# Spacing and redistribution of the GpSimd row scatters for the last two routing groups

A Trainium2 kernel in raw Bass, reviewed for correctness before it was run.

## The reference

~~~python
import numpy as np
import jax
import jax.numpy as jnp
def _softmax(x, axis=-1):
    return jax.nn.softmax(x, axis=axis)
def _gelu(x):
    return jax.nn.gelu(x, approximate=True)
def _silu(x):
    return jax.nn.silu(x)
def _sigmoid(x):
    return jax.nn.sigmoid(x)
def _layernorm(x, axis=-1, eps=1e-05):
    m = jnp.mean(x, axis=axis, keepdims=True)
    v = jnp.var(x, axis=axis, keepdims=True)
    return (x - m) / jnp.sqrt(v + eps)
def _scatter_add(tgt, idx, src, axis=0):
    return tgt.at[idx].add(src)
def _segment_sum(src, seg, n):
    return jax.ops.segment_sum(src, seg, n)
kernel_name = 'mk_flamingo_gated_d1_seqx_r8_b4b61e'
def setup_inputs(seed: int=0):
    np.random.seed(seed)
    _w = jnp.asarray
    def _rec_inputs():
        import jax
        import jax.numpy as jnp
        _rk = jax.random.key(seed)
        x = 2.818e-05 + 1 * jax.random.normal(jax.random.fold_in(_rk, 1), (16, 128, 128), jnp.float32)
        _lenS = 128 - jax.random.randint(jax.random.fold_in(_rk, 7), (16,), 0, max(1, 128 // 4) + 1, jnp.int32)
        _lenS2 = 128 - jax.random.randint(jax.random.fold_in(_rk, 8), (16,), 0, max(1, 128 // 4) + 1, jnp.int32)
        _ctx_2048P = jax.random.normal(jax.random.fold_in(_rk, 11), (16, 16, 256), jnp.float32)
        _ctx_2048c = jax.random.dirichlet(jax.random.fold_in(_rk, 511), 0.3 * jnp.ones((16,), jnp.float32), (16, 128))
        _ctx_2048t = jnp.einsum('bsk,bkd->bsd', _ctx_2048c, _ctx_2048P)
        _ctx_2048t = _ctx_2048t * jax.lax.rsqrt(jnp.mean(jnp.square(_ctx_2048t)) + 1e-12) * 0.953939
        ctx_2048 = -0.000125008 + 0.999885 * (_ctx_2048t + 0.3 * jax.random.normal(jax.random.fold_in(_rk, 611), (16, 128, 256), jnp.float32))
        _validS = jnp.arange(128)[None, :] < _lenS[:, None]
        _validS2 = jnp.arange(128)[None, :] < _lenS2[:, None]
        _causal = jnp.tril(jnp.ones((128, 128), dtype=bool))
        mask_BxS2_fk1 = jnp.where(jnp.broadcast_to(_validS2[:, :], (16, 128)), 1.0, 0.0).astype(jnp.float32)
        _g = jax.random.normal(jax.random.fold_in(_rk, 9001), (2, 1), jnp.float32)
        _g = jnp.sign(_g) * jnp.maximum(jnp.abs(_g), 1.0) + (_g == 0) * 1.0
        g_xattn = _g[0]
        g_ffn = _g[1]
        return (x, ctx_2048, mask_BxS2_fk1, g_xattn, g_ffn)
    x, ctx_2048, mask_BxS2_fk1, g_xattn, g_ffn = _rec_inputs()
    def _L0_xattn_setup():
        import jax, jax.numpy as jnp
        import numpy as np
        B, S, T = (32, 64, 64)
        SRC_SIZE, TGT_SIZE, OUT_SIZE, NUM_HEAD = (256, 128, 128, 8)
        HEAD_DIM = OUT_SIZE // NUM_HEAD
        key = jax.random.key(seed)
        ks = jax.random.split(key, 12)
        src = jax.random.normal(ks[0], (B, S, SRC_SIZE), dtype=jnp.float32)
        tgt = jax.random.normal(ks[1], (B, T, TGT_SIZE), dtype=jnp.float32)
        src_mask = (jax.random.uniform(ks[2], (B, S)) > 0.3).astype(jnp.float32)
        src_mask = src_mask.at[:, 0].set(1.0)
        tgt_mask = (jax.random.uniform(ks[3], (B, T)) > 0.3).astype(jnp.float32)
        tgt_mask = tgt_mask.at[:, 0].set(1.0)
        def lin(k, out_f, in_f):
            return jax.random.normal(k, (out_f, in_f), dtype=jnp.float32) / np.sqrt(in_f)
        W_src = lin(ks[4], 2 * OUT_SIZE, SRC_SIZE)
        b_src = jnp.zeros((2 * OUT_SIZE,), jnp.float32)
        W_tgt = lin(ks[5], OUT_SIZE, TGT_SIZE)
        b_tgt = jnp.zeros((OUT_SIZE,), jnp.float32)
        W_out = lin(ks[6], OUT_SIZE, OUT_SIZE + TGT_SIZE)
        b_out = jnp.zeros((OUT_SIZE,), jnp.float32)
        return {'src': src, 'tgt': tgt, 'src_mask': src_mask, 'tgt_mask': tgt_mask, 'W_src': W_src, 'b_src': b_src, 'W_tgt': W_tgt, 'b_tgt': b_tgt, 'W_out': W_out, 'b_out': b_out}
    _L0_xattn_all = _L0_xattn_setup()
    _L0_xattn_in = {k: v for k, v in _L0_xattn_all.items() if k in ('W_src', 'b_src', 'W_tgt', 'b_tgt', 'W_out', 'b_out')}
    del _L0_xattn_all
    def _L0_ffn_setup():
        import jax, jax.numpy as jnp
        import numpy as np
        TOP_K = 2
        ROUTE_SCALE = 1.0
        EPS = 1e-20
        key = jax.random.key(seed)
        ks = jax.random.split(key, 8)
        dim, hid, E, X = (128, 352, 8, 1)
        std = 0.02
        x = jax.random.normal(ks[0], (2, 256, dim), dtype=jnp.float32)
        w1 = jax.random.normal(ks[1], (E, hid, dim), dtype=jnp.float32) * std
        w2 = jax.random.normal(ks[2], (E, dim, hid), dtype=jnp.float32) * std
        w3 = jax.random.normal(ks[3], (E, hid, dim), dtype=jnp.float32) * std
        new_w1 = jax.random.normal(ks[4], (X, hid, dim), dtype=jnp.float32) * std
        new_w2 = jnp.zeros((X, dim, hid), dtype=jnp.float32)
        new_w3 = jax.random.normal(ks[5], (X, hid, dim), dtype=jnp.float32) * std
        gate_weight = jax.random.normal(ks[6], (E, dim), dtype=jnp.float32) * std
        new_gate_weight = jax.random.normal(ks[7], (X, dim), dtype=jnp.float32) * std
        gate_bias = jnp.zeros((X,), dtype=jnp.float32)
        return dict(x=x, w1=w1, w2=w2, w3=w3, new_w1=new_w1, new_w2=new_w2, new_w3=new_w3, gate_weight=gate_weight, new_gate_weight=new_gate_weight, gate_bias=gate_bias)
    _L0_ffn_all = _L0_ffn_setup()
    _L0_ffn_in = {k: v for k, v in _L0_ffn_all.items() if k in ('w1', 'w2', 'w3', 'new_w1', 'new_w2', 'new_w3', 'gate_weight', 'new_gate_weight', 'gate_bias')}
    del _L0_ffn_all
    return {'x': x, 'ctx_2048': ctx_2048, 'mask_BxS2_fk1': mask_BxS2_fk1, 'g_xattn': g_xattn, 'g_ffn': g_ffn, 'L0_xattn_W_src': _L0_xattn_in['W_src'], 'L0_xattn_b_src': _L0_xattn_in['b_src'], 'L0_xattn_W_tgt': _L0_xattn_in['W_tgt'], 'L0_xattn_b_tgt': _L0_xattn_in['b_tgt'], 'L0_xattn_W_out': _L0_xattn_in['W_out'], 'L0_xattn_b_out': _L0_xattn_in['b_out'], 'L0_ffn_w1': _L0_ffn_in['w1'], 'L0_ffn_w2': _L0_ffn_in['w2'], 'L0_ffn_w3': _L0_ffn_in['w3'], 'L0_ffn_new_w1': _L0_ffn_in['new_w1'], 'L0_ffn_new_w2': _L0_ffn_in['new_w2'], 'L0_ffn_new_w3': _L0_ffn_in['new_w3'], 'L0_ffn_gate_weight': _L0_ffn_in['gate_weight'], 'L0_ffn_new_gate_weight': _L0_ffn_in['new_gate_weight'], 'L0_ffn_gate_bias': _L0_ffn_in['gate_bias']}
def reference(x, ctx_2048, mask_BxS2_fk1, g_xattn, g_ffn, L0_xattn_W_src, L0_xattn_b_src, L0_xattn_W_tgt, L0_xattn_b_tgt, L0_xattn_W_out, L0_xattn_b_out, L0_ffn_w1, L0_ffn_w2, L0_ffn_w3, L0_ffn_new_w1, L0_ffn_new_w2, L0_ffn_new_w3, L0_ffn_gate_weight, L0_ffn_new_gate_weight, L0_ffn_gate_bias):
    import jax
    import jax.numpy as jnp
    def _L0_xattn_ref(src, tgt, src_mask, tgt_mask, W_src, b_src, W_tgt, b_tgt, W_out, b_out):
        import jax, jax.numpy as jnp
        import numpy as np
        B, S, T = (32, 64, 64)
        SRC_SIZE, TGT_SIZE, OUT_SIZE, NUM_HEAD = (256, 128, 128, 8)
        HEAD_DIM = OUT_SIZE // NUM_HEAD
        b, s, _ = src.shape
        t = tgt.shape[1]
        src_trans = jnp.einsum('bsf,of->bso', src, W_src) + b_src
        tgt_trans = jnp.einsum('btf,of->bto', tgt, W_tgt) + b_tgt
        src_trans = src_trans * src_mask[:, :, None]
        tgt_trans = tgt_trans * tgt_mask[:, :, None]
        src_key, src_val = jnp.split(src_trans, 2, axis=2)
        k = src_key.reshape(b, s, NUM_HEAD, HEAD_DIM)
        v = src_val.reshape(b, s, NUM_HEAD, HEAD_DIM)
        q = tgt_trans.reshape(b, t, NUM_HEAD, HEAD_DIM)
        scores = jnp.einsum('bthd,bshd->bhts', q, k) / np.sqrt(HEAD_DIM)
        scores = jnp.where(src_mask[:, None, None, :] == 0, -jnp.inf, scores)
        attn = jax.nn.softmax(scores, axis=-1)
        tgt_update = jnp.einsum('bhts,bshd->bthd', attn, v).reshape(b, t, OUT_SIZE)
        cat_tgt = jnp.concatenate([tgt, tgt_update], axis=2)
        return jnp.einsum('btf,of->bto', cat_tgt, W_out) + b_out
    def _L0_ffn_ref(x, w1, w2, w3, new_w1, new_w2, new_w3, gate_weight, new_gate_weight, gate_bias):
        import jax, jax.numpy as jnp
        import numpy as np
        TOP_K = 2
        ROUTE_SCALE = 1.0
        EPS = 1e-20
        bs, slen, dim = x.shape
        x_flat = x.reshape(-1, dim)
        ew1 = jnp.concatenate([w1, new_w1], axis=0)
        ew2 = jnp.concatenate([w2, new_w2], axis=0)
        ew3 = jnp.concatenate([w3, new_w3], axis=0)
        gate = jnp.concatenate([gate_weight, new_gate_weight], axis=0)
        e_orig = w1.shape[0]
        e_tot = gate.shape[0]
        bias = jnp.concatenate([jnp.zeros((e_orig,), x.dtype), gate_bias])
        scores = jax.nn.sigmoid((x_flat @ gate.T + bias).astype(jnp.float32))
        top_scores, selected = jax.lax.top_k(scores, TOP_K)
        top_scores = top_scores / (jnp.sum(top_scores, axis=-1, keepdims=True) + EPS)
        top_scores = top_scores * ROUTE_SCALE
        onehot = jax.nn.one_hot(selected, e_tot, dtype=jnp.float32)
        cw = jnp.einsum('tk,tke->te', top_scores, onehot)
        out = jnp.zeros_like(x_flat)
        for e in range(e_tot):
            h = jax.nn.silu(x_flat @ ew1[e].T) * (x_flat @ ew3[e].T)
            out = out + cw[:, e:e + 1] * (h @ ew2[e].T)
        return out.reshape(bs, slen, dim)
    x = x + jnp.tanh(g_xattn[0]) * _L0_xattn_ref(ctx_2048, _layernorm(x, axis=-1), mask_BxS2_fk1, mask_BxS2_fk1, L0_xattn_W_src, L0_xattn_b_src, L0_xattn_W_tgt, L0_xattn_b_tgt, L0_xattn_W_out, L0_xattn_b_out)
    x = x + jnp.tanh(g_ffn[0]) * _L0_ffn_ref(_layernorm(x, axis=-1), L0_ffn_w1, L0_ffn_w2, L0_ffn_w3, L0_ffn_new_w1, L0_ffn_new_w2, L0_ffn_new_w3, L0_ffn_gate_weight, L0_ffn_new_gate_weight, L0_ffn_gate_bias)
    return x
_drawn_inputs = setup_inputs
def setup_inputs(seed=0):
    import zlib
    import numpy as np
    out = dict(_drawn_inputs(seed))
    spreads = {'L0_xattn_b_src': (0.0, 0.1),
     'L0_xattn_b_tgt': (0.0, 0.8),
     'L0_xattn_b_out': (0.0, 0.1),
     'L0_ffn_new_w2': (0.0, 0.8)}
    factors = {'L0_ffn_w1': 8.0,
     'L0_ffn_w2': 8.0,
     'L0_ffn_w3': 8.0,
     'L0_ffn_new_w1': 5.917,
     'L0_ffn_new_w3': 5.871,
     'L0_ffn_gate_weight': 7.78,
     'L0_ffn_new_gate_weight': 6.76}
    for name, (base, spread) in spreads.items():
        noise = np.random.default_rng([zlib.crc32(name.encode()), seed]).standard_normal(out[name].shape)
        drawn = base * np.exp(spread * noise) if base else spread * noise
        out[name] = jnp.asarray(drawn.astype(out[name].dtype))
    for name, factor in factors.items():
        out[name] = (out[name] * factor).astype(out[name].dtype)
    return out
~~~

## The kernel before

This version passed the check below.

Parts that the change does not touch are left out, as marked.

~~~python
from contextlib import ExitStack
import concourse.bass as bass
from concourse import mybir
ALU = mybir.AluOpType
ACT = mybir.ActivationFunctionType
AX = mybir.AxisListType
F32 = mybir.dt.float32
BF16 = mybir.dt.bfloat16
I32 = mybir.dt.int32
F32R = mybir.dt.float32r
P = 128
NB = 16
D = 128
FC = 2
H, HD = 8, 16
HP = 32
UN = 4
NG = NB // UN
GT = UN * P
NE, HID = 9, 352
CH = [0, 128, 224]
NC = len(CH)
KH_POOL, KH_DVE = 1, 2
HH, RH = H // 2, P // 2
NT = 2 * NB + NE - 1
TR = 8
PARTS = [slice(0, 4), slice(4, 8), slice(8, 12), slice(12, 14), slice(14, 16)]
RW = D + 2
C_ID, C_WEIGHT = D, D + 1
CAP = NB * P + P
EARLY = (TR, TR)
TILES = EARLY + (NT - sum(EARLY),)
PACK, SHIFT = TR // 2, NE
NOWHERE = 1 << 20
SCALE = HD ** -0.5
MASKED = -1.0e30
LN_EPS = 1e-5
TOP_EPS = 1e-20
KNEE = 8.0
FLOOR = -88.72
STRETCH = 1024.0
FIRST = {"ident": P, "head_rows": HH, "gates": 2, "b_key": 1, "b_qry": 1, "b_val": D}
CONSTS = {"mask_t": NB, "b_res": D, "rows_below": P, "experts": NE, "first_rows": NE, "first_ids": 2 * UN, "nowhere": 1, "gate_b": NE}
ROW_CONSTS = {"first_tiles": NE, "experts_upto": NE * NE, "tiles": NT, "digits": NT}
ROUNDER = 1.5 * 2.0 ** 23
NCTX, WARM = 3, 24
def build(nc, x, ctxT, mask, first, consts, row_consts, w_srcT, w_tgtT, w_outT, w13T, w2T, gateT, x_rows, y_rows, out):
    with ExitStack() as ctx:
        def sb(name, shape, dt=F32):
            return ctx.enter_context(nc.sbuf_tensor(name, shape, dt))
        def ps(name, shape):
            return ctx.enter_context(nc.psum_tensor(name, shape, F32))
        def sem(name):
            return ctx.enter_context(nc.semaphore(name))
        fst, cst = sb("fst", [P, sum(FIRST.values())]), sb("cst", [P, sum(CONSTS.values())])
        row_cst, part = sb("row_cst", [1, sum(ROW_CONSTS.values())]), {}
        for whole, widths in ((fst, FIRST), (cst, CONSTS), (row_cst, ROW_CONSTS)):
            at = 0
            for name, width in widths.items():
                part[name] = whole[:, at:at + width]
                at += width
        ident, head_rows = part["ident"], part["head_rows"]
        gates, tgates = part["gates"], sb("tgates", [P, 2])
        w_src = sb("w_src", [P, FC, 2 * D])
        w_tgt = sb("w_tgt", [P, D])
        w_out, w_outg = sb("w_out", [P, 2, D]), sb("w_outg", [P, 2, D])
        b_key, b_qry, b_val = part["b_key"], part["b_qry"], part["b_val"]
        b_res, b_resg, mask_t = part["b_res"], sb("b_resg", [P, D]), part["mask_t"]
        bias_b = sb("bias_b", [P, NB * P], BF16)
        share = sb("share", [P, P], BF16)
        minus_half, minus_one = sb("minus_half", [P, UN]), sb("minus_one", [P, UN])
        xs = sb("xs", [P, NB, D])
        st1, mv1 = sb("st1", [P, NB, 6]), sb("mv1", [P, NB, 2])
        ve1, rs1 = sb("ve1", [P, NB]), sb("rs1", [P, NB])
        less1, off1 = sb("less1", [P, NB]), sb("off1", [P, NB])
        qT = sb("qT", [P, (NB + 1) * P])
        vals, factors = sb("vals", [P, NB, H, HD + 1]), sb("factors", [P, NB, HD + 1])
        v_cur = sb("v_cur", [P, UN, H, HP])
        less, probs = sb("less", [P, 2, H]), sb("probs", [P, 2, H, P])
        probsT = sb("probsT", [P, 2, H, P])
        oT = sb("oT", [P, 2, 2, P])
        rden, upd, ulT = sb("rden", [P, 2, H]), sb("upd", [P, 2, D]), sb("ulT", [P, 2, 2, P])
        st2, mv2, ve2, rs2 = sb("st2", [P, 2, 6]), sb("mv2", [P, 2, 2]), sb("ve2", [P, 2]), sb("rs2", [P, 2])
        gate_w, gate_bb = sb("gate_w", [P, NE]), part["gate_b"]
        GZ = UN * NE
        z, logits, sigs = sb("z", [P, GZ]), sb("logits", [P, GZ + 1]), sb("sigs", [P, GZ + 1])
        over = sb("over", [P, GZ])
        key = sb("key", [P, UN, NE])
        top, top_at = sb("top", [P, UN, 8]), sb("top_at", [P, UN, 8], mybir.dt.uint32)
        choices, chosen_of = sb("choices", [P, 2, UN, NE]), sb("chosen_of", [P, 2, UN, NE])
        slots_of = sb("slots_of", [P, 2, UN, NE])
        both = sb("both", [P, UN, NE], BF16)
        total, sel_sig = sb("total", [P, UN]), sb("sel_sig", [P, 2, UN])
        placed = sb("placed", [P, 2, UN + 1, NE])
        rows_below, ones = sb("rows_below", [P, P], BF16), sb("ones", [P, P], BF16)
        slot_f, slot = sb("slot_f", [P, 2, UN]), sb("slot", [P, 2, 2, UN], I32)
        stage = sb("stage", [P, 2, 2, UN, RW])
        in_tiles, tile_count, tiles_of = sb("in_tiles", [1, NE]), sb("tile_count", [1, NE]), sb("tiles_of", [1, NE])
        upto, end, jump = sb("upto", [1, NE, NE]), sb("end", [1, NE]), sb("jump", [1, NE])
        reach, step_of, used = sb("reach", [1, NE + 1]), sb("step_of", [1, NE]), sb("used", [1, NE + 1])
        jumped, row_f, row_of = sb("jumped", [1, NT, NE]), sb("row_f", [1, NT]), sb("row_of", [1, NT], I32)
        passed, expert_f = sb("passed", [1, NT, NE]), sb("expert_f", [1, NT])
        digits, packed_f = sb("digits", [1, NT]), sb("packed_f", [1, NT // PACK])
        experts_packed = sb("experts_packed", [1, NT // PACK + 1], I32)
        pads = sb("pads", [P, NE, RW])
        ids_in = sb("ids_in", [P, TR], I32)
        xg, xg_high, xg_low, ids, zero = sb("xg", [P, TR, RW]), sb("xg_high", [P, 2, P], F32R), sb("xg_low", [P, 2, P], F32R), sb("ids", [P, TR], I32), sb("zero", [P, 1], I32)
        flat = [t[:].rearrange("p a h t -> p (a h t)") for t in (probs, probsT)]
        gated, hid = (flat[0][:, i * 2 * HID:(i + 1) * 2 * HID].rearrange("p (r h) -> p r h", r=2) for i in range(2))
        hidT = flat[1][:, 0:2 * NC * P].rearrange("p (r c t) -> p r c t", r=2, c=NC)
        yt = flat[1][:, 2 * NC * P:2 * NC * P + TR * D].rearrange("p (r d) -> p r d", r=TR)
        kheads = sb("kheads", [P, HH, NB * P])
        ys = kheads[:].rearrange("p h t -> p (h t)")[:, 0:2 * NB * D].rearrange("p (b c d) -> p b c d", b=NB, c=2)
        w13_high, w13_low = sb("w13_high", [P, NE, 2, HID], F32R), sb("w13_low", [P, NE, 2, HID], F32R)
        with ExitStack() as projections:
            mask_b, ctx_r, xn1, xn1T, kT = (projections.enter_context(nc.sbuf_tensor(n, shape, F32)) for n, shape in (
                ("mask_b", [P, NB * P]), ("ctx_r", [P, NCTX, FC, GT]), ("xn1", [P, 2, UN, D]), ("xn1T", [P, 2, GT]), ("kT", [P, 2, GT])))
        w2 = sb("w2", [P, NE, NC, D])
        score_ps = ps("score_ps", [P, 2, H, P])
        pt_ps = ps("pt_ps", [P, 2, UN, P])
        ps_a, ps_b = ps("ps_a", [P, GT]), ps("ps_b", [P, GT])
        bank = [score_ps[:, i // 2, UN * (i % 2):UN * (i % 2) + UN, :] for i in range(4)]
        bank += [pt_ps[:, 0, :, :], pt_ps[:, 1, :, :]]
        bank = [b.rearrange("p a t -> p (a t)") for b in bank] + [ps_a[:, :], ps_b[:, :]]
        ld_src, ld_first, ld_rest, ld_tgt, ld_out, ld_gate, ld_row = (sem(n) for n in (
            "ld_src", "ld_first", "ld_rest", "ld_tgt", "ld_out", "ld_gate", "ld_row"))
        ones_set = sem("ones_set")
        ld_x = [sem(f"ld_x{n}") for n in range(NG)]
        ld_ctx, ld_msk = [sem(f"ld_ctx{n}") for n in range(NG)], [sem(f"ld_msk{n}") for n in range(NG)]
        ld_w2, st_pad = sem("ld_w2"), sem("st_pad")
        ld_w13 = [sem(f"ld_w13_{n}") for n in range(NE // 3)]
        st_rows = [sem(f"st_rows{n}") for n in range(UN)]
        ld_tile = [sem(f"ld_tile{n}") for n in range(TR)]
        st_last = [sem(f"st_last{n}") for n in range(UN)]
        st_y = [sem(f"st_y{n}") for n in range(TR)]
        ld_y = [sem(f"ld_y{n}") for n in range(len(PARTS))]
        x2_stored, x2_back, st_out = sem("x2_stored"), sem("x2_back"), sem("st_out")
        dve_chain, act_chain, pool_set, table_chain = sem("dve_chain"), sem("act_chain"), sem("pool_set"), sem("table_chain")
        scaled_w = sem("scaled_w")
        stats1, var1, rstd1, ln1 = sem("stats1"), sem("var1"), sem("rstd1"), sem("ln1")
        scale1 = sem("scale1")
        xn1_turned, xn1_copied = sem("xn1_turned"), sem("xn1_copied")
        v_mm, k_mm, q_mm, r_mm = sem("v_mm"), sem("k_mm"), sem("q_mm"), sem("r_mm")
        v_done, k_done, q_done, r_done = sem("v_done"), sem("k_done"), sem("q_done"), sem("r_done")
        kh_pool, kh_dve, kh_act, res_done, bias_set = sem("kh_pool"), sem("kh_dve"), sem("kh_act"), sem("res_done"), sem("bias_set")
        v_set, scores, lessened, prob = (sem(n) for n in ("v_set", "scores", "lessened", "prob"))
        pt_a, pt_b, pt_copied, pv, o_copied = sem("pt_a"), sem("pt_b"), sem("pt_copied"), sem("pv"), sem("o_copied")
        o_turned, rdened, normed, ul_turned, ul_copied = (sem(n) for n in ("o_turned", "rdened", "normed", "ul_turned", "ul_copied"))
        o_mm, x2_done, eps_added, var2, rstd2, ln2 = (sem(n) for n in (
            "o_mm", "x2_done", "eps_added", "var2", "rstd2", "ln2"))
        lg_mm, lg_kept, lg_ready, sig_exp, route_chain = (sem(n) for n in (
            "lg_mm", "lg_kept", "lg_ready", "sig_exp", "route_chain"))
        ids_cast, ids_copied, kept, w_high, w_low = sem("ids_cast"), sem("ids_copied"), sem("kept"), sem("w_high"), sem("w_low")
        pad_set, chosen, ranked, ranks_kept, weighed, label_set, rows_known, table_set = (sem(n) for n in (
            "pad_set", "chosen", "ranked", "ranks_kept", "weighed", "label_set", "rows_known", "table_set"))
        x_turned, x_high, x_low, h1_mm, h3_mm, silu_done, hid_done = (sem(n) for n in (
            "x_turned", "x_high", "x_low", "h1_mm", "h3_mm", "silu_done", "hid_done"))
        hid_turned, hid_copied, y_mm, y_done, y_added = (sem(n) for n in ("hid_turned", "hid_copied", "y_mm", "y_done", "y_added"))
        last_copied = sem("last_copied")
        block = ctx.enter_context(nc.Block())
        def turns(step):
            for k in range(NB + 1):
                step(k, k % UN, k // UN)
        def routed(k, r, at):
            group, rest = divmod(k - at, UN)
            return group if r == at % UN and 0 <= group < NG else None
        def on(k, lag):
            return 0 <= k - lag < NB
        def after(b, n):
            return b >= n
        def tile_turns(eng, step, between):
            for k in range(sum(EARLY)):
                step(k, k % TR, k // TR)
                between(k)
            with eng.Fori(sum(EARLY) // TR, NT // TR) as i:
                for r in range(TR):
                    step(i * TR + r, r, i)
            for k in range(NT, NT + 3):
                step(k, k % TR, k // TR)
        def has(k, lag):
            return not isinstance(k, int) or 0 <= k - lag < NT
        def is_last(t):
            return isinstance(t, int) and t == NT - 1
        @block.sync
        def _(sp):
            def load_x(n):
                sp.dma_start(xs[:, n * UN:(n + 1) * UN, :], x[:, n * UN:(n + 1) * UN, :]).then_inc(ld_x[n], 16)
            def load_ctx(j):
                cols = slice(j * GT, (j + 1) * GT)
                sp.dma_start(ctx_r[:, j % NCTX, :, :], ctxT[:, :, cols]).then_inc(ld_ctx[j], 16)
            def load_mask(j):
                cols = slice(j * GT, (j + 1) * GT)
                sp.dma_start(mask_b[:, cols], mask[cols].partition_broadcast(P)).then_inc(ld_msk[j], 16)
            def load_w13(n):
                sp.dma_start(w13_low[:, 3 * n:3 * n + 3].bitcast(F32), w13T[3 * n:3 * n + 3].rearrange("e p a b -> p e a b")).then_inc(ld_w13[n], 16)
            sp.dma_start(w_src[:], w_srcT).then_inc(ld_src, 16)
            load_ctx(0)
            sp.dma_start(w_tgt[:], w_tgtT).then_inc(ld_tgt, 16)
            load_mask(0)
            load_ctx(1)
            load_mask(1)
# ... lines 202 to 256 left out
        def _(act):
# ... lines 258 to 308 left out
            def step(k, r, i):
                if on(k, 1):
                    b, q = k - 1, (r - 1) % 2
                    if after(b, 2):
                        act.wait_ge(pv, b - 1)
                    act.wait_ge(pt_a, b + 1)
                    nc.scalar.copy(probsT[:, q, 0:UN, :], pt_ps[:, 0, :, :]).then_inc(pt_copied, 1)
                    act.wait_ge(pt_b, b + 1)
                    nc.scalar.copy(probsT[:, q, UN:H, :], pt_ps[:, 1, :, :]).then_inc(pt_copied, 1)
                if on(k, 2) or on(k, 3):
                    turned_back(k)
                if on(k, 0):
                    exps(k, r, 0)
                if on(k, 1):
                    b = k - 1
                    act.wait_ge(pv, b + 1)
                    if after(b, 2):
                        act.wait_ge(o_turned, b - 1)
                    nc.scalar.copy(oT[:, (r - 1) % 2, :, :], ps_a[:, 0:2 * P].rearrange("p (a t) -> p a t", a=2)).then_inc(o_copied, 1)
                if on(k, 0):
                    exps(k, r, 1)
                if k < 2:
                    high(7 + k)
                if routed(k, r, 6) is not None:
                    sigmoid_exps(routed(k, r, 6))
            def sigmoid_exps(g):
                act.wait_ge(lg_ready, g + 1)
                if g >= 1:
                    act.wait_ge(weighed, g)
                nc.scalar.activation(sigs[:], logits[:], ACT.Exp, scale=-1.0).then_inc(sig_exp, 1)
            def turned_back(k):
                act.wait_ge(ul_turned, k - 1)
                if k >= 4:
                    act.wait_ge(o_mm, min(k - 3, NB))
                low, high = 0 if on(k, 2) else 1, 2 if on(k, 3) else 1
                nc.scalar.copy(ulT[:, k % 2, low:high, :], ps_b[:, low * P:high * P].rearrange("p (a t) -> p a t", a=high - low)).then_inc(ul_copied, 1)
            turns(step)
            nc.scalar.preload_act_table(ACT.Silu)
            def tile(k, r, i):
                if has(k, 0):
                    act.wait_ge(x_turned, k + 1)
                    if not isinstance(k, int) or k >= 2:
                        act.wait_ge(h3_mm, k - 1)
                    nc.scalar.copy(xg_high[:, r % 2, :], bank[6][:, 0:P]).then_inc(x_high, 1)
                if has(k, 1):
                    t, q = k - 1, (r - 1) % 2
                    act.wait_ge(h1_mm, t + 1)
                    if not isinstance(t, int) or t >= 2:
                        act.wait_ge(hid_done, t - 1)
                    nc.scalar.activation(gated[:, q, :], bank[q][:, 0:HID], ACT.Silu).then_inc(silu_done, 1)
                if has(k, 3):
                    t, place = k - 3, (r - 3) % TR
                    turn = i if r >= 3 else i - 1
                    act.wait_ge(y_mm, t + 1)
                    if not isinstance(k, int) or t >= TR:
                        act.wait_ge(st_y[place], turn * 16)
                    nc.scalar.activation(yt[:, place, :], bank[1 if is_last(t) else 5][:, 0:D], ACT.Copy, scale=xg[:, place, C_WEIGHT:C_WEIGHT + 1]).then_inc(y_done, 1)
                if has(k, 2) and not is_last(k - 2):
                    t, q = k - 2, r % 2
                    act.wait_ge(hid_turned, t + 1)
                    if not isinstance(t, int) or t >= 2:
                        act.wait_ge(y_mm, t - 1)
                    nc.scalar.copy(hidT[:, q, :, :], bank[4][:, 0:NC * P].rearrange("p (c t) -> p c t", c=NC)).then_inc(hid_copied, 1)
            def between(k):
                if k == 0:
                    turned_back(NB + 1)
                if k == 2:
                    turned_back(NB + 2)
                if k == 3:
                    sigmoid_exps(NG - 1)
                    nc.scalar.preload_act_table(ACT.Silu)
            tile_turns(act, tile, between)
        @block.gpsimd
        def _(pool):
            nc.gpsimd.memset(ones[:], 1.0).then_inc(ones_set, 1)
            nc.gpsimd.memset(minus_half[:], -0.5)
            nc.gpsimd.memset(minus_one[:], -1.0)
            nc.gpsimd.memset(share[:], 1.0 / RH)
            nc.gpsimd.memset(zero[:], 0)
            nc.gpsimd.memset(vals[:, :, :, HD:HD + 1], 1.0)
            nc.gpsimd.memset(pads[:], 0.0).then_inc(pad_set, 1)
            pool.wait_ge(pad_set, 1)
            nc.gpsimd.memset(v_cur[:], 0.0).then_inc(pool_set, 1)
            pool.wait_ge(pool_set, 1)
            def rstd(j):
                here = slice(j * UN, (j + 1) * UN)
                pool.wait_ge(var1, j + 1)
                nc.gpsimd.tensor_tensor(rs1[:, here], ve1[:, here], minus_half[:], ALU.pow).then_inc(scale1, 1)
                nc.gpsimd.tensor_tensor(less1[:, here], mv1[:, here, 0], minus_one[:], ALU.mult).then_inc(scale1, 1)
                pool.wait_ge(scale1, 2 * j + 2)
                nc.gpsimd.tensor_tensor(off1[:, here], less1[:, here], rs1[:, here], ALU.mult).then_inc(rstd1, 1)
            rstd(0)
            pool.wait_ge(ld_first, 16)
            pool.wait_ge(ld_rest, 16)
            nc.gpsimd.tensor_copy(pads[:, :, C_ID], part["nowhere"].to_broadcast([P, NE])).then_inc(pad_set, 1)
            rstd(1)
            pool.wait_ge(scaled_w, 2)
            for j in range(NG):
                pool.wait_ge(k_done, j + 2)
                for h in range(KH_POOL):
                    last = nc.gpsimd.tensor_tensor(kheads[:, h, j * GT:(j + 1) * GT], kT[:, j % 2, :],
                                                   head_rows[:, h:h + 1].to_broadcast([P, GT]), ALU.mult)
                last.then_inc(kh_pool, 1)
                if j + 2 < NG:
                    rstd(j + 2)
                pool.wait_ge(r_done, j + 2)
                here = xs[:, j * UN:(j + 1) * UN, :]
                nc.gpsimd.tensor_tensor(here, here, b_resg[:].unsqueeze(1).to_broadcast([P, UN, D]), ALU.add).then_inc(res_done, 1)
            def step(k, r, i):
                if on(k, 0):
                    if after(k, UN):
                        pool.wait_ge(pv, k - UN + 1)
                    nc.gpsimd.tensor_tensor(v_cur[:, r, :, 0:HD + 1], vals[:, k, :, :], factors[:, k:k + 1, :].to_broadcast([P, H, HD + 1]), ALU.mult).then_inc(v_set, 1)
                if on(k, 3):
                    rstd2_of(k - 3)
                for p in range(UN):
                    if routed(k, r, 2 * UN + 1 + min(p, 2)) is not None:
                        scatter(routed(k, r, 2 * UN + 1 + min(p, 2)), p)
                if on(k, 3):
                    keep(k - 3)
            def keep(b):
                par, place = b // UN % 2, b % UN
                pool.wait_ge(ln2, b + 1)
                nc.gpsimd.tensor_copy(stage[:, par, 1, place, 0:D], stage[:, par, 0, place, 0:D]).then_inc(kept, 1)
            def rstd2_of(b):
                q = b % 2
                pool.wait_ge(var2, b + 1)
                nc.gpsimd.tensor_scalar(ve2[:, q:q + 1], mv2[:, q, 1:2], LN_EPS, None, ALU.add).then_inc(eps_added, 1)
                pool.wait_ge(eps_added, b + 1)
                nc.gpsimd.tensor_tensor(rs2[:, q:q + 1], ve2[:, q:q + 1], minus_half[:, 0:1], ALU.pow).then_inc(rstd2, 1)
            def scatter(g, p):
                par = g % 2
                pool.wait_ge(label_set, g + 1)
                if g == 0 and p == 0:
                    pool.wait_ge(st_pad, 2 * 16)
                pool.wait_ge(kept, g * UN + p + 1)
                for c in range(2):
                    pool.indirect_dma_start(x_rows[:, :], bass.IndirectOffsetOnAxis(ap=slot[:, par, c, p:p + 1], axis=0), stage[:, par, c, p, :], None,
                                            bounds_check=last_slot, oob_is_err=False).then_inc(st_rows[p] if g < NG - 1 else st_last[p], 16)
            pool.wait_ge(v_done, NG + 1)
            pool.wait_ge(q_done, NG + 1)
            pool.wait_ge(bias_set, 2)
            last_slot = pool.to_reg(NE * CAP - 1)
            turns(step)
            last_row = pool.to_reg(2 * NB * P - 1)
            def tile(k, r):
                for t in {NT - 2: (k, k + 1), NT - 1: ()}.get(k, (k,)):
                    at = t % TR
                    pool.wait_ge(ids_cast, t + 1)
                    nc.gpsimd.tensor_tensor(ids[:, at:at + 1], ids_in[:, at:at + 1], zero[:], ALU.add).then_inc(ids_copied, 1)
                    pool.wait_ge(ids_copied, t + 1)
                pool.wait_ge(y_done, k + 1)
                pool.indirect_dma_start(y_rows[:, :], bass.IndirectOffsetOnAxis(ap=ids[:, r:r + 1], axis=0), yt[:, r, :], None,
                                        bounds_check=last_row, oob_is_err=False).then_inc(st_y[r], 16)
            rstd2_of(NB - 2)
            scatter(NG - 2, 0)
            keep(NB - 2)
            scatter(NG - 2, 1)
            rstd2_of(NB - 1)
            scatter(NG - 2, 2)
            keep(NB - 1)
            scatter(NG - 2, 3)
            for k in range(NT):
                tile(k, k % TR)
                if k in (3, 4):
                    for p in range(2):
                        scatter(NG - 1, 2 * (k - 3) + p)
        @block.vector
        def _(dve):
            links = [0]
            def link(ins):
                links[0] += 1
                ins.then_inc(dve_chain, 1)
                dve.wait_ge(dve_chain, links[0])
            for s, places in ((v_done, 1), (k_done, 1), (q_done, 1), (r_done, 1), (xn1_copied, 1), (kh_pool, 2), (kh_act, 2)):
                dve.sem_inc(s, places)
            nc.vector.memset(qT[:, NB * P:(NB + 1) * P], 0.0)
            nc.vector.memset(logits[:, GZ:GZ + 1], KNEE).then_inc(r_mm, 2)
            def stats(j):
                dve.wait_ge(ld_x[j], 16)
                for b in range(j * UN, (j + 1) * UN):
                    nc.vector.bn_stats(st1[:, b, :], xs[:, b, :]).then_inc(stats1, 1)
                dve.wait_ge(stats1, (j + 1) * UN)
                for b in range(j * UN, (j + 1) * UN):
                    last = nc.vector.bn_aggr(mv1[:, b, :], st1[:, b, :])
                link(last)
                here = slice(j * UN, (j + 1) * UN)
                nc.vector.tensor_scalar(ve1[:, here], mv1[:, here, 1], LN_EPS, None, ALU.add).then_inc(var1, 1)
            def mask_bias(j):
                cols = slice(j * GT, (j + 1) * GT)
                nc.vector.tensor_scalar(bias_b[:, cols], mask_b[:, cols], 0.0, MASKED, ALU.is_equal, ALU.mult).then_inc(bias_set, 1)
            def from_consts():
                dve.wait_ge(ld_rest, 16)
                nc.vector.tensor_copy(factors[:, :, 0:HD], mask_t[:].unsqueeze(2).to_broadcast([P, NB, HD]))
                nc.vector.tensor_scalar(factors[:, :, HD:HD + 1], mask_t[:].unsqueeze(2), 0.0, None, ALU.not_equal).then_inc(bias_set, 1)
                nc.vector.tensor_copy(rows_below[:], part["rows_below"])
                nc.vector.tensor_copy(placed[:, 1, UN, :], part["first_rows"])
                nc.vector.memset(reach[:], 0.0)
                nc.vector.memset(used[:], 0.0)
                nc.vector.memset(experts_packed[:, NT // PACK:], 0)
            stats(0)
            dve.wait_ge(ld_first, 16)
            def low(e):
                dve.wait_ge(w_high, e + 1)
                nc.vector.tensor_tensor(w13_low[:, e], w13_low[:, e].bitcast(F32), w13_high[:, e].bitcast(F32), ALU.subtract).then_inc(w_low, 1)
            def spread(j):
                dve.wait_ge(k_done, j + 2)
                for h in range(KH_POOL, KH_DVE):
                    last = nc.vector.tensor_scalar(kheads[:, h, j * GT:(j + 1) * GT], kT[:, j % 2, :], head_rows[:, h:h + 1], None, ALU.mult)
                last.then_inc(kh_dve, 1)
            for j in range(NG):
                r, here, cols = j % 2, slice(j * UN, (j + 1) * UN), slice(j * GT, (j + 1) * GT)
                dve.wait_ge(v_mm, j + 1)
                nc.vector.tensor_tensor(vals[:, here, :, 0:HD], bank[0].rearrange("p (b h d) -> p b h d", b=UN, h=H),
                                        b_val[:].rearrange("p (h d) -> p h d", h=H).unsqueeze(1).to_broadcast([P, UN, H, HD]), ALU.add).then_inc(v_done, 1)
                if j == 0:
                    stats(1)
                dve.wait_ge(ld_msk[j], 16)
                dve.wait_ge(k_mm, j + 1)
                dve.wait_ge(kh_pool, j + 1)
                dve.wait_ge(kh_act, j + 1)
                nc.vector.scalar_tensor_tensor(kT[:, r, :], bank[1], b_key[:, 0:1], mask_b[:, cols], ALU.add, ALU.mult).then_inc(k_done, 1)
                dve.wait_ge(q_mm, j + 1)
                nc.vector.scalar_tensor_tensor(qT[:, cols], bank[2], b_qry[:, 0:1], mask_b[:, cols], ALU.add, ALU.mult).then_inc(q_done, 1)
                mask_bias(j)
                if j == 0:
                    from_consts()
                if j + 2 < NG:
                    stats(j + 2)
                if j + 1 == NG:
                    spread(j)
                dve.wait_ge(r_mm, j + 3)
                nc.vector.tensor_tensor(xs[:, here, :], bank[3].rearrange("p (b d) -> p b d", b=UN), xs[:, here, :], ALU.add).then_inc(r_done, 1)
                if j + 1 < NG:
                    spread(j)
                if j >= 2:
                    low(j - 2)
            route_links = {}
            LINKS = {"clamp": 1, "keys": 4, "choose": 3, "weigh": 4, "place": 2}
            def route_link(g, stage_name, ins):
                route_links[stage_name] = route_links.get(stage_name, 0) + 1
                before = sum(n for name, n in LINKS.items() if list(LINKS).index(name) < list(LINKS).index(stage_name))
                ins.then_inc(route_chain, 1)
                dve.wait_ge(route_chain, g * sum(LINKS.values()) + before + route_links[stage_name])
            def clamp(g):
                route_links.clear()
                dve.wait_ge(lg_kept, g + 1)
                nc.vector.tensor_scalar(logits[:, 0:GZ], z[:], FLOOR, None, ALU.max).then_inc(lg_ready, 1)
                route_link(g, "clamp", nc.vector.tensor_scalar(key[:].rearrange("p b e -> p (b e)"), z[:], FLOOR, KNEE, ALU.max, ALU.min))
                assert route_links["clamp"] == LINKS["clamp"]
            def make_keys(g):
                route_links.clear()
                dve.wait_ge(sig_exp, g + 1)
                route_link(g, "keys", nc.vector.tensor_scalar(sigs[:], sigs[:], 1.0, None, ALU.add))
                route_link(g, "keys", nc.vector.reciprocal(sigs[:], sigs[:]))
                knee = sigs[:, GZ:GZ + 1]
                route_link(g, "keys", nc.vector.tensor_scalar(over[:], sigs[:, 0:GZ], knee, knee, ALU.max, ALU.subtract))
                flat_key = key[:].rearrange("p b e -> p (b e)")
                route_link(g, "keys", nc.vector.scalar_tensor_tensor(flat_key, over[:], STRETCH, flat_key, ALU.mult, ALU.add))
                assert route_links["keys"] == LINKS["keys"]
            def choose(g):
                route_links.clear()
                for b in range(UN):
                    last = nc.vector.max(top[:, b, :], key[:, b, :])
                route_link(g, "choose", last)
                for b in range(UN):
                    last = nc.vector.max_index(top_at[:, b, :], top[:, b, :], key[:, b, :])
                route_link(g, "choose", last)
                last = nc.vector.tensor_tensor(choices[:], part["experts"].unsqueeze(1).unsqueeze(1).to_broadcast([P, 2, UN, NE]),
                                               top_at[:, :, 0:2].rearrange("p b c -> p c b").unsqueeze(3).to_broadcast([P, 2, UN, NE]), ALU.is_equal)
                route_link(g, "choose", last)
                assert route_links["choose"] == LINKS["choose"]
                if g >= 1:
                    dve.wait_ge(ranked, g)
                nc.vector.tensor_tensor(both[:], choices[:, 0, :, :], choices[:, 1, :, :], ALU.add).then_inc(chosen, 1)
            def of_choices(v):
                return v.unsqueeze(1).to_broadcast([P, 2, GZ])
            flat_choices, flat_of, flat_slots = (t[:].rearrange("p c b e -> p c (b e)") for t in (choices, chosen_of, slots_of))
            def weigh(g):
                route_links.clear()
                dve.wait_ge(chosen, g + 1)
                route_link(g, "weigh", nc.vector.tensor_tensor(flat_of, flat_choices, of_choices(sigs[:, 0:GZ]), ALU.mult))
                route_link(g, "weigh", nc.vector.tensor_reduce(sel_sig[:], chosen_of[:], AX.X, ALU.add))
                route_link(g, "weigh", nc.vector.scalar_tensor_tensor(total[:], sel_sig[:, 0, :], TOP_EPS, sel_sig[:, 1, :], ALU.add, ALU.add))
                route_link(g, "weigh", nc.vector.reciprocal(total[:], total[:]))
                for p in range(UN):
                    if g >= 2:
                        dve.wait_ge(st_rows[p], (g - 1) * 32)
                nc.vector.scalar_tensor_tensor(stage[:, g % 2, :, :, C_WEIGHT], sel_sig[:], tgates[:, 1:2], total[:].unsqueeze(1).to_broadcast([P, 2, UN]),
                                               ALU.mult, ALU.mult).then_inc(weighed, 1)
                nc.vector.tensor_scalar(stage[:, g % 2, :, :, C_ID], part["first_ids"].rearrange("p (c b) -> p c b", c=2), 2.0 * UN * P * g, None, ALU.add)
                assert route_links["weigh"] == LINKS["weigh"]
            def place_rows(g):
                route_links.clear()
                dve.wait_ge(ranks_kept, g + 1)
                ranked_row = placed[:, g % 2, 0:UN, :].rearrange("p b e -> p (b e)")
                route_link(g, "place", nc.vector.tensor_tensor(flat_slots, flat_choices, of_choices(ranked_row), ALU.mult))
# ... lines 606 to 689 left out
            def table_counts(n):
                tiles, first, by_expert = table_span(n)
                if n == 0:
                    dve.wait_ge(ld_row, 16)
                spare = (P - 1) / 2 if n == len(EARLY) else -(P - 1) / 2
                rows = placed[0:1, (n + 1) % 2, UN, :]
                table_link(nc.vector.tensor_scalar(in_tiles[:], rows, spare, 1.0 / P, ALU.add, ALU.mult))
                table_link(nc.vector.scalar_tensor_tensor(tile_count[:], in_tiles[:], ROUNDER, part["first_tiles"][0:1], ALU.add, ALU.subtract))
                table_link(nc.vector.tensor_tensor(tiles_of[:], tile_count[:], used[:, 0:NE], ALU.subtract))
# ... lines 699 to 1028 left out
def kernel(x, ctx_2048, mask_BxS2_fk1, g_xattn, g_ffn, L0_xattn_W_src, L0_xattn_b_src, L0_xattn_W_tgt, L0_xattn_b_tgt,
# ... lines 1030 to 1042 left out
    parts = {
# ... lines 1044 to 1059 left out
        "digits": np.tile(float(SHIFT) ** np.arange(PACK), NT // PACK),
# ... lines 1061 to 1081 left out
    args = [nc.dram_tensor(k, v.shape, mybir.dt.from_np(v.dtype), kind="ExternalInput").ap() for k, v in arrays.items()]
    out = nc.dram_tensor("out_0", (NB, P, D), F32, kind="ExternalOutput").ap()
    x_rows = nc.dram_tensor("x_rows", (NE * CAP + P, RW), F32).ap()
    y_rows = nc.dram_tensor("y_rows", (2 * NB * P, D), F32).ap()
# ... lines 1086 to 1089 left out
~~~

## The change

The change spreads out the indirect DMAs that scatter normalised rows into `x_rows` for the last two groups, so that they do not leave the GpSimd queue in a burst. A short GpSimd memset of a new scratch buffer, `spare`, goes in front of each of these scatters as a spacer. The last group's four scatters, issued two at a time after tiles 3 and 4, now go one per tile after tiles 3 to 6, each followed by one more spacer. The data moved and the semaphore totals are meant to stay the same.

~~~diff
--- before.py
+++ after.py
@@ -67,9 +67,9 @@
         b_key, b_qry, b_val = part["b_key"], part["b_qry"], part["b_val"]
         b_res, b_resg, mask_t = part["b_res"], sb("b_resg", [P, D]), part["mask_t"]
         bias_b = sb("bias_b", [P, NB * P], BF16)
         share = sb("share", [P, P], BF16)
-        minus_half, minus_one = sb("minus_half", [P, UN]), sb("minus_one", [P, UN])
+        minus_half, minus_one, spare = sb("minus_half", [P, UN]), sb("minus_one", [P, UN]), sb("spare", [P, 3 * D])
         xs = sb("xs", [P, NB, D])
         st1, mv1 = sb("st1", [P, NB, 6]), sb("mv1", [P, NB, 2])
         ve1, rs1 = sb("ve1", [P, NB]), sb("rs1", [P, NB])
         less1, off1 = sb("less1", [P, NB]), sb("off1", [P, NB])
@@ -435,15 +435,19 @@
                 pool.wait_ge(var2, b + 1)
                 nc.gpsimd.tensor_scalar(ve2[:, q:q + 1], mv2[:, q, 1:2], LN_EPS, None, ALU.add).then_inc(eps_added, 1)
                 pool.wait_ge(eps_added, b + 1)
                 nc.gpsimd.tensor_tensor(rs2[:, q:q + 1], ve2[:, q:q + 1], minus_half[:, 0:1], ALU.pow).then_inc(rstd2, 1)
-            def scatter(g, p):
+            def space():
+                nc.gpsimd.memset(spare[:], 0.0)
+            def scatter(g, p, copies=(0, 1)):
                 par = g % 2
                 pool.wait_ge(label_set, g + 1)
                 if g == 0 and p == 0:
                     pool.wait_ge(st_pad, 2 * 16)
                 pool.wait_ge(kept, g * UN + p + 1)
-                for c in range(2):
+                for c in copies:
+                    if g >= NG - 2:
+                        space()
                     pool.indirect_dma_start(x_rows[:, :], bass.IndirectOffsetOnAxis(ap=slot[:, par, c, p:p + 1], axis=0), stage[:, par, c, p, :], None,
                                             bounds_check=last_slot, oob_is_err=False).then_inc(st_rows[p] if g < NG - 1 else st_last[p], 16)
             pool.wait_ge(v_done, NG + 1)
             pool.wait_ge(q_done, NG + 1)
@@ -469,11 +473,11 @@
             keep(NB - 1)
             scatter(NG - 2, 3)
             for k in range(NT):
                 tile(k, k % TR)
-                if k in (3, 4):
-                    for p in range(2):
-                        scatter(NG - 1, 2 * (k - 3) + p)
+                if k in range(3, 3 + UN):
+                    scatter(NG - 1, k - 3)
+                    space()
         @block.vector
         def _(dve):
             links = [0]
             def link(ins):
~~~

## The check

The check is the build for the chip, then a run in the instruction-level simulator with its race detector on. The run must end, and the outputs must be finite and agree with the reference within bounds. The ways it can end:

A. it passes
B. a data race: two accesses to the same memory (SBUF, PSUM or DRAM) that nothing orders, a PSUM bank conflict among them
C. a semaphore race: a wait that different increments can meet, or an increment or clear that is not ordered with a wait and can change what the wait sees
D. deadlock or hang: instructions wait on each other for ever, whether the build finds the cycle, the simulator stops, or the run times out
E. NaN or inf turns up in an output or on the way
F. wrong values: finite, but they differ from the reference by more than the check allows
G. a read of memory that was never written or still holds another tile's data, or an access out of bounds
H. the build refuses the kernel: no space, an operand or instruction that the hardware rules do not allow, or a check of the builder such as low-precision accumulation
I. the chip stops the program with an error

## The review, before the run

**Write after write on `spare` (least trusted place).** Only `space()` touches this buffer, through `nc.gpsimd.memset(spare[:], 0.0)`. The memset carries no `then_inc`, and nothing reads the buffer.
- Inside one `scatter(g, p)` the order is memset, DMA, memset, DMA, with no wait between the two memsets. Both write all 128 partitions with the same zeros.
- They run on one engine with identical patterns. The Trainium skill's GPSIMD Engine Reference gives each core its own 16 partitions and has it start its next instruction after its share of the previous one. Each byte is therefore written twice by one core, in order. No cross-core read exists, which is the case that page warns about.
- The remaining danger is a detector that demands a semaphore even for same-engine overwrites. The older code waits between the `pads` memset and the later `pads[:, :, C_ID]` write, and between the `v_cur` memset and its later writes. Those waits also protect real reads, such as `minus_half` in `rstd`, so they do not settle the question.

**SBUF space.** `spare` adds 3·128·4 = 1536 bytes per partition.
- The large items are `kheads` 32768, the two `w13` buffers 50688, the `projections` scope 32768, `xs` 8192, `qT` and `vals` 8704 each, `probs` and `probsT` 8192 each, and `stage` 8320.
- All tensors come to about 208.4 kB, or about 209.1 kB with 32-byte rounding. `w2` (13824) reuses the closed `projections` space.
- With `spare` the total is about 210.7 kB. The usable size is about 208 KiB, or 212,992 bytes, so it fits with about 2 kB left.

**Semaphore counts.** `copies` defaults to `(0, 1)` and no call overrides it, so each `scatter` still issues two DMAs of 16.
- `st_rows[p]` still reaches 96 over groups 0 to 2, which agrees with `dve.wait_ge(st_rows[p], (g - 1) * 32)`.
- `st_last[p]` still reaches 32. `range(3, 3 + UN)` is k = 3, 4, 5, 6, so p = 0 to 3 occurs once each.
- The memsets increment nothing.

**Deadlock from the later issue.** `st_last[2]` and `st_last[3]` now follow pool tiles 5 and 6, where before they followed tile 4.
- Pool tile 6 waits for `y_done` 7. ScalarE gives that in its step 9, after `x_turned` 10, so tiles 0 to 9 must already be loaded.
- `EARLY = (8, 8)` makes the first 16 tiles full tiles from groups 0 to 2. At least (3072 − 9·127)/128, rounded up to 16 tiles, are full by then. Only tiles from 16 on need the last group's rows.
- A tile ring of eight places puts the load of tile 16 behind tile 8's completion, and the last scatter is issued before pool tile 7. No cycle appears, although the sync engine's wait on `st_last` is in omitted code.
- The wait on `label_set` for the last group stays after k = 3. That is no earlier than before.

**Buffers still in flight.** Group 3 uses `stage[:, 1]` and `slot[:, 1]`. No later group overwrites them, so reading them later is harmless. `kept` is still waited on per block before the DMA.

**DRAM rows.** The last group's scatters already overlapped loads of earlier tiles from `x_rows`. They write other rows, and no load that needs them loses its semaphore.

**Names and scope.** `table_counts` assigns a local `spare`. This shadows the tensor only inside that function, so `space()` still closes over the tensor.

**Numerics and rules.** An fp32 memset on GpSimd into SBUF is legal. No value, index or weight changes, and no new uninitialised read exists.

Chances: A 0.60, B 0.27, C 0.01, D 0.05, E 0.01, F 0.01, G 0.01, H 0.03, I 0.01.

Forecast: A

## The result

The version failed with a data race.

~~~text
RaceCondition: Single-core race (core 0)
WRITE(spare) without proper synchronization with prior op WRITE(spare) which is Pool instruction #111, but this WRITE is only synchronized with Pool instructions through #109.
Prior Instruction I-1527 :  PL Memset wait:S[kept]>=9 out=[dt.float32@spare_set:[[384, 128], [1, 384]]] mode=Const constant=0 
Current Instruction I-1529 :  PL Memset out=[dt.float32@spare_set:[[384, 128], [1, 384]]] mode=Const constant=0 
~~~

## The repair

A later version passed the same check. Against the failing version:

~~~diff
--- before.py
+++ after.py
@@ -62,19 +62,19 @@
         ident, head_rows = part["ident"], part["head_rows"]
         gates, tgates = part["gates"], sb("tgates", [P, 2])
         w_src = sb("w_src", [P, FC, 2 * D])
         w_tgt = sb("w_tgt", [P, D])
         w_out, w_outg = sb("w_out", [P, 2, D]), sb("w_outg", [P, 2, D])
         b_key, b_qry, b_val = part["b_key"], part["b_qry"], part["b_val"]
         b_res, b_resg, mask_t = part["b_res"], sb("b_resg", [P, D]), part["mask_t"]
         bias_b = sb("bias_b", [P, NB * P], BF16)
         share = sb("share", [P, P], BF16)
-        minus_half, minus_one, spare = sb("minus_half", [P, UN]), sb("minus_one", [P, UN]), sb("spare", [P, 3 * D])
+        minus_half, minus_one, spare = sb("minus_half", [P, UN]), sb("minus_one", [P, UN]), sb("spare", [P, 3 * D], BF16)
         xs = sb("xs", [P, NB, D])
         st1, mv1 = sb("st1", [P, NB, 6]), sb("mv1", [P, NB, 2])
         ve1, rs1 = sb("ve1", [P, NB]), sb("rs1", [P, NB])
         less1, off1 = sb("less1", [P, NB]), sb("off1", [P, NB])
         qT = sb("qT", [P, (NB + 1) * P])
         vals, factors = sb("vals", [P, NB, H, HD + 1]), sb("factors", [P, NB, HD + 1])
         v_cur = sb("v_cur", [P, UN, H, HP])
         less, probs = sb("less", [P, 2, H]), sb("probs", [P, 2, H, P])
         probsT = sb("probsT", [P, 2, H, P])
@@ -144,18 +144,19 @@
         v_done, k_done, q_done, r_done = sem("v_done"), sem("k_done"), sem("q_done"), sem("r_done")
         kh_pool, kh_dve, kh_act, res_done, bias_set = sem("kh_pool"), sem("kh_dve"), sem("kh_act"), sem("res_done"), sem("bias_set")
         v_set, scores, lessened, prob = (sem(n) for n in ("v_set", "scores", "lessened", "prob"))
         pt_a, pt_b, pt_copied, pv, o_copied = sem("pt_a"), sem("pt_b"), sem("pt_copied"), sem("pv"), sem("o_copied")
         o_turned, rdened, normed, ul_turned, ul_copied = (sem(n) for n in ("o_turned", "rdened", "normed", "ul_turned", "ul_copied"))
         o_mm, x2_done, eps_added, var2, rstd2, ln2 = (sem(n) for n in (
             "o_mm", "x2_done", "eps_added", "var2", "rstd2", "ln2"))
         lg_mm, lg_kept, lg_ready, sig_exp, route_chain = (sem(n) for n in (
             "lg_mm", "lg_kept", "lg_ready", "sig_exp", "route_chain"))
+        spaced = sem("spaced")
         ids_cast, ids_copied, kept, w_high, w_low = sem("ids_cast"), sem("ids_copied"), sem("kept"), sem("w_high"), sem("w_low")
         pad_set, chosen, ranked, ranks_kept, weighed, label_set, rows_known, table_set = (sem(n) for n in (
             "pad_set", "chosen", "ranked", "ranks_kept", "weighed", "label_set", "rows_known", "table_set"))
         x_turned, x_high, x_low, h1_mm, h3_mm, silu_done, hid_done = (sem(n) for n in (
             "x_turned", "x_high", "x_low", "h1_mm", "h3_mm", "silu_done", "hid_done"))
         hid_turned, hid_copied, y_mm, y_done, y_added = (sem(n) for n in ("hid_turned", "hid_copied", "y_mm", "y_done", "y_added"))
         last_copied = sem("last_copied")
         block = ctx.enter_context(nc.Block())
         def turns(step):
@@ -430,20 +431,23 @@
                 par, place = b // UN % 2, b % UN
                 pool.wait_ge(ln2, b + 1)
                 nc.gpsimd.tensor_copy(stage[:, par, 1, place, 0:D], stage[:, par, 0, place, 0:D]).then_inc(kept, 1)
             def rstd2_of(b):
                 q = b % 2
                 pool.wait_ge(var2, b + 1)
                 nc.gpsimd.tensor_scalar(ve2[:, q:q + 1], mv2[:, q, 1:2], LN_EPS, None, ALU.add).then_inc(eps_added, 1)
                 pool.wait_ge(eps_added, b + 1)
                 nc.gpsimd.tensor_tensor(rs2[:, q:q + 1], ve2[:, q:q + 1], minus_half[:, 0:1], ALU.pow).then_inc(rstd2, 1)
+            spaces = [0]
             def space():
-                nc.gpsimd.memset(spare[:], 0.0)
+                nc.gpsimd.memset(spare[:], 0.0).then_inc(spaced, 1)
+                spaces[0] += 1
+                pool.wait_ge(spaced, spaces[0])
             def scatter(g, p, copies=(0, 1)):
                 par = g % 2
                 pool.wait_ge(label_set, g + 1)
                 if g == 0 and p == 0:
                     pool.wait_ge(st_pad, 2 * 16)
                 pool.wait_ge(kept, g * UN + p + 1)
                 for c in copies:
                     if g >= NG - 2:
                         space()
~~~

## Which parts matter

Each of these was run through the same check:

- only the part of the repair at lines 71 to 71 (from `minus_half, minus_one, spare = sb("minus_half", [P, UN]), sb("minus_on`) of the failing version: failed with a data race, as before
- only the part of the repair at lines 153 to 153 (from `ids_cast, ids_copied, kept, w_high, w_low = sem("ids_cast"), sem("ids_`) of the failing version: failed with a data race, as before
- the repair without its part at lines 71 to 71 (from `minus_half, minus_one, spare = sb("minus_half", [P, UN]), sb("minus_on`) of the failing version: passed the check
- the repair without its part at lines 439 to 440 (from `def space():`) of the failing version: failed with a data race, as before

## Why

The fault is in the new spacer, `nc.gpsimd.memset(spare[:], 0.0)`. Every call writes the whole of `spare`. The memset has no `then_inc`, and `space()` waits for nothing, so nothing in it tells a later instruction that an earlier memset has finished.

The message can be tied to one call.
- The prior memset carries `wait:S[kept]>=9`. It comes from `pool.wait_ge(kept, g * UN + p + 1)`, and 9 = 2·4 + 0 + 1 gives g = 2 and p = 0.
- In `step`, the scatter of p = 0 has lag `2 * UN + 1` = 9. Group 2 would need k = 17, but `turns` stops at k = `NB` = 16. So this is the later call `scatter(NG - 2, 0)`, the first for which `if g >= NG - 2:` holds.
- I-1527 is the memset in front of copy 0, and I-1529 is the memset in front of copy 1. Only the indirect DMA of copy 0 is issued between them. The code puts no wait after that DMA, and the DMA itself orders neither memset.

The wait on `kept` is met by `keep(8)`, which ran earlier on the same engine and says nothing about the memset. The second memset has no wait at all. Its knowledge of Pool therefore stops before the first one: "only synchronized with Pool instructions through #109", while the prior write is #111. The checker does not count program order on Pool as order between two writes. It reports the first such pair.

That #109 is the `eps_added` instruction of `rstd2_of(NB - 2)` fits: its completion is waited for, then come the `pow` and the memset. The message does not name it.

The repair gives each memset `.then_inc(spaced, 1)` and follows it with `pool.wait_ge(spaced, spaces[0])`. There are 20 calls: 2 groups × 4 scatters × 2 copies, plus 4 after the tiles. The semaphore climbs from 1 to 20 with one memset in flight at a time, so no other increment can meet a wait early. This is a real completion wait: it orders the two writes and does not merely hide them.

The runs separate the parts. Without the new `space()` body the race returns. The semaphore declaration alone also fails, since nothing uses it; it is there only because the new body needs the name. The BF16 dtype has nothing to do with the fault: alone it still fails, and the repair without it passes. That passing run keeps the fp32 buffer and the scatters after tiles 3 to 6, so the space and the move pass this check.

The increment and the wait were not tried apart. Giving each call its own columns of `spare`, or dropping the memsets, was not run.

## On a chip

By what is shown, only the checker objects: both memsets write the same zeros, and nothing in the lines shown reads `spare`. The Trainium skill's GPSIMD Engine Reference has each Q7 core take its own 16 partitions of every instruction and begin the next once its share is done, so one core writes each byte twice, and either order leaves zeros. No chip run is shown.

## The review in hindsight

The review found the right place, called it least trusted, and stated the exact danger: "a detector that demands a semaphore even for same-engine overwrites". It gave B 0.27 and still chose A.

The step that went wrong is letting "Each byte is therefore written twice by one core, in order." carry the forecast. By the page it cites the sentence holds, but it is an argument about the chip. The check includes a race detector, and nothing showed that the detector credits Pool with program order.

The review then set aside the evidence in the code: "Those waits also protect real reads, such as `minus_half` in `rstd`, so they do not settle the question." Yet `pads` is written whole by a memset and later in column `C_ID`, both on Pool, with `pool.wait_ge(pad_set, 1)` between. In `tile`, the engine waits on its own `ids_copied`, and in `rstd2_of` on its own `eps_added`, though both of these guard reads. This code makes Pool wait for Pool, and the new memset was a repeated full overwrite on Pool with neither an increment nor a wait for the one before. That pattern should have outweighed the harmless values.

Its counts, its space estimate and its finding of no cycle agree with the passing run that keeps the fp32 buffer and the moved scatters.

## What to carry to other kernels

When a change adds a filler or delay instruction, treat its scratch output as a real buffer: ask what orders each write after the previous write of the same bytes. Under this race detector, two Pool writes of the same memory need a completion wait or an explicit drain between them even when they are on one engine, write equal values and are never read. A DMA issued between them, or a wait that an instruction before the first write already meets, supplies no such order. Keep the question whether the chip would be harmed apart from the question whether the check accepts the code.
